# A change to a kernel

A Trainium2 kernel in raw Bass. Each change is traced through the code before it is run; then its result is given, and at the end why.

## The inputs

From the reference program:

~~~python
kernel_name = 'mk_hybrid_d1_jaxref_r8_09f96b'
~~~

The reference program's inputs, by name, type and shape:

~~~text
L0_attn_a_x: float32 [4, 256, 256]
L0_attn_a_w_dq: float32 [192, 256]
L0_attn_a_w_uq: float32 [256, 192]
L0_attn_a_w_dkv: float32 [64, 256]
L0_attn_a_w_uk: float32 [256, 64]
L0_attn_a_w_uv: float32 [256, 64]
L0_attn_a_w_qr: float32 [1024, 192]
L0_attn_a_w_kr: float32 [1024, 256]
L0_attn_a_w_out: float32 [256, 256]
L0_attn_b_Wq: float32 [256, 256]
L0_attn_b_Wk: float32 [256, 64]
L0_attn_b_Wv: float32 [256, 64]
L0_attn_b_Wo: float32 [256, 256]
L0_ffn_router_w: float32 [8, 256]
L0_ffn_Wg: float32 [8, 688, 256]
L0_ffn_Wu: float32 [8, 688, 256]
L0_ffn_Wd: float32 [8, 256, 688]
~~~

## The kernel

This version passes the check below. Parts that the changes do not touch are left out, as marked.

~~~python
import math
from contextlib import ExitStack
import numpy as np
import concourse.bass as bass
from concourse import mybir
F32 = mybir.dt.float32
BF16 = mybir.dt.bfloat16
U16 = mybir.dt.uint16
I32 = mybir.dt.int32
U32 = mybir.dt.uint32
ALU = mybir.AluOpType
ACT = mybir.ActivationFunctionType
AX = mybir.AxisListType.X
P = 128
B, S, D = 4, 256, 256
T = B * S
NT = T // P
KD = D // P
EPS = 1e-5
HA, HDA, RD, CQ, CKV = 16, 16, 64, 192, 64
# ... lines 21 to 24 left out
CQH = CQ // 2
RA = 96
PARTS = 3
# ... lines 28 to 30 left out
E, I, TOPK = 8, 688, 2
IH = I // 2
GU = 2 * I
CH = [115, 115, 115, 115, 114, 114]
CO = [0, 115, 230, 345, 460, 574]
ROUTED = T * TOPK
SLOTS_T = (ROUTED - E) // P + E
SLOTS = SLOTS_T * P
def shape_constants():
    def bf16(x):
        return (np.ascontiguousarray(x, dtype=np.float32).view(np.uint32) >> 16).astype(np.uint16)
# ... lines 42 to 52 left out
    masks = np.stack([np.concatenate([none, diag], 1), np.concatenate([diag.T, none], 1)], 1)
    sel = np.arange(PARTS * 32)[:, None] % 32 == np.arange(32)[None, :]
    tri = q[:, None] < q[None, :]
    e = np.arange(E, dtype=np.float32)
    small = np.concatenate([
        e,
        np.repeat(e[:, None], E, 1).T.reshape(-1) * P,
        (e[None, :] < e[:, None]).astype(np.float32).reshape(-1),
        np.arange(24, dtype=np.float32),
    ]).astype(np.float32)
# ... lines 63 to 69 stand in the diff
        def sb(name, shape, dt):
            return ctx.enter_context(nc.sbuf_tensor(name, shape, dt))
        def sem(name):
            return ctx.enter_context(nc.semaphore(name))
        wgu = sb("wgu", [P, E * KD * GU], F32)
        R1 = sb("R1", [P, E * 6 * D], F32)
        R2 = sb("R2", [P, 6144], F32)
        xres = sb("xres", [P, NT, D], F32)
        XN = sb("XN", [P, NT * D], F32)
        xnT = sb("xnT", [P, KD, T], F32)
# ... lines 80 to 85 left out
        ident = sb("ident_sb", [P, P], F32)
# ... lines 87 to 89 left out
        xn = XN[:, :].rearrange("p (t d) -> p t d", t=NT)
# ... lines 91 to 121 left out
        nmax = XN[:, 1536:1600].rearrange("p (q h) -> p q h", q=2)
        nrem = XN[:, 1600:1664].rearrange("p (q h) -> p q h", q=2)
        rec = XN[:, 1664:1672].rearrange("p (q j) -> p q j", q=2)
        nparts = XN[:, 1672:1768].bitcast(BF16).rearrange("p (q n h) -> p q n h", q=2, n=PARTS)
# ... lines 126 to 128 left out
        bst = stat[:, 0:NT * 6].rearrange("p (t n) -> p t n", t=NT)
        mv = stat[:, 48:48 + NT * 2].rearrange("p (t n) -> p t n", t=NT)
        var = stat[:, 64:72]
        std = stat[:, 72:80]
        rstd = stat[:, 80:88]
        slot = stat[:, 88:104].bitcast(I32)
        w01 = sb("w01", [P, 2, NT], F32)
# ... lines 136 to 141 left out
        yo = R2[:, o:o + 512].rearrange("p (n d) -> p n d", n=2); o += 512
        rw = R2[:, o:o + KD * E].rearrange("p (k e) -> p k e", k=KD); o += KD * E
# ... lines 144 to 151 left out
        ntl = R2[:, o:o + E]; o += E
        base = R2[:, o:o + E]; o += E
        posb = R2[:, o:o + 64].rearrange("p (t e) -> p t e", t=NT); o += 64
        slf = R2[:, o:o + 16]; o += 16
        ecm = R2[0:1, o:o + 24 * 7].rearrange("p (i e) -> p i e", e=7); o += 168
        eidf = R2[0:1, o:o + 24]; o += 24
        eid = R2[0:1, o:o + 24].bitcast(I32); o += 24
        dlt = R2[:, o:o + NT]; o += NT
        ex1 = R2[:, o:o + NT]; o += NT
        den = R2[:, o:o + NT]; o += NT
# ... lines 162 to 167 stand in the diff
        qsb = [st[0:RBZ, 0:HB * S // 2].bitcast(BF16).rearrange("p (h s) -> p h s", h=HB) for st in heads_b]
        ksb = [st[0:RBZ, HB * S // 2:].bitcast(BF16).rearrange("p (h s) -> p h s", h=KVB) for st in heads_b]
        vall = R2[:, 5120:5120 + NT * 64].rearrange("p (t n) -> p t n", t=NT)
        rtb = PTR[:, 0:2048].rearrange("p (m c a s) -> p m c a s", m=2, c=2, a=2)
        rsb = PTR[:, 2048:3072].rearrange("p (m a s) -> p m a s", m=2, a=2)
        rem = XN[:, 0:512].rearrange("p (a s) -> p a s", a=2)
        qparts = XN[:, 512:2048].bitcast(BF16).rearrange("p (m n a s) -> p m n a s", m=2, n=PARTS, a=2)
# ... lines 175 to 250 stand in the diff
            return (GB, (lambda h: qsb[b % 2][:, h, :]), (lambda h: ksb[b % 2][:, h // 4, :]), (lambda h: h // 4), HDB,
                    SCALE_B, wob)
# ... lines 253 to 255 left out
        def banks(l, g, shifted):
            first = 3 * (g % 2) if l == 0 else 0 if shifted else 3
            return BK[first:first + 3]
        def scores_tensor(l, b, g):
            s = AT[l]
            G, q, k, v, hd, scale, wo = heads(l, b)
            bank = banks(l, g, False)
            if g == 0 and l == 0:
                if b == 0:
                    nc.tensor.wait_ge(PA["evac_v"], 2 * len(BY_V))
                    nc.tensor.wait_ge(PA["evac_s"], 2 * len(BY_S))
                nc.tensor.wait_ge(PA["placed_k"], b * PLACED_K + PLACED_K)
                nc.tensor.wait_ge(s["placed"], b * PLACED_A + PLACED_A)
            if g == 0 and l == 2:
                if b == 0:
                    nc.tensor.wait_ge(PB["vall"], 1)
                    nc.tensor.wait_ge(PB["prod"], B + 1)
                nc.tensor.wait_ge(s["placed"], b * PLACED_B + PLACED_B)
            if g == G // 2 and l == 2:
                nc.tensor.wait_ge(PB["placed_2"], b * PLACED_B + PLACED_B)
            def free(i):
                if l == 2:
                    later(nc.tensor, s["maxima"], max(3 * (b * G + g - 1) + i + 1, 0))
                    if i == 2 and g == 0:
                        later(nc.tensor, s["max_e"], b)
                elif i == 0 and g >= 2:
                    nc.tensor.wait_ge(s["maxima"], b * 3 * G + 3 * (g - 1))
# ... lines 283 to 303 left out
            nc.tensor.wait_ge(s["lo"], b + 1)
# ... lines 305 to 315 left out
                nc.tensor.wait_ge(s["max_e"], b + 1)
            def free(i):
                if l == 2:
                    later(nc.tensor, s["exps"], max(3 * (b * G + g - 1) + i + 1, 0))
                elif i == 0 and g < 2:
                    nc.tensor.wait_ge(s["maxima"], (b + 1) * 3 * G)
                elif i == 0:
                    nc.tensor.wait_ge(s["exps"], b * 3 * G + 3 * (g - 1))
# ... lines 324 to 350 left out
            nc.tensor.wait_ge(s["exps"], b * 3 * G + 3 * (g + 1))
            later(nc.tensor, s["pv_e"], b * G + g)
            if g == (2 if l else 0):
                later(nc.tensor, s["added"], b)
            if g == 0 and l == 0:
                nc.tensor.wait_ge(PA["evac_s"], (b + 1) * len(BY_S))
            elif g == 0:
                nc.tensor.wait_ge(s["values"], b + 1)
# ... lines 359 to 370 left out
            nc.tensor.wait_ge(s["pv_e"], b * G + g + 1)
# ... lines 372 to 377 left out
        def all_t_tensor(l, b):
            s = AT[l]
            G = heads(l)[0]
            nc.tensor.wait_ge(s["divided"], b * G + G)
            for kk in range(KD):
                for t in range(2):
                    last = nc.tensor.transpose(BK[7][:, (2 * kk + t) * P:(2 * kk + t + 1) * P],
                                               otok[:, t, kk * P:(kk + 1) * P], ident[:, :])
            last.then_inc(s["all_t"], 1)
        def project_tensor(l, b):
            s = AT[l]
            G, wo = heads(l)[0], heads(l)[6]
            nc.tensor.wait_ge(s["all_e"], b + 1)
            if l == 2 and b < B - 1:
                nc.tensor.wait_ge(s["pv_e"], (b + 1) * G + 2)
            for t in range(2):
                for kk in range(KD):
                    last = nc.tensor.matmul(BK[6][:, t * D:(t + 1) * D], oT[:, kk, t * P:(t + 1) * P], wo[:, kk, :],
                                            start=kk == 0, stop=kk == KD - 1)
            last.then_inc(s["projected"], 1)
        def add_vector(l, b):
# ... lines 399 to 401 left out
            nc.vector.tensor_tensor(xb, xb, BK[6][:, :].rearrange("p (q d) -> p q d", q=2), ALU.add).then_inc(s["added"], 1)
        def maxima_vector(l, b, g):
            s = AT[l]
            G = heads(l)[0]
            bank = banks(l, g, False)
            nc.vector.wait_ge(s["scores"], b * 3 * G + 3 * g + 1)
            nc.vector.tensor_reduce(nmax[:, 0, 4 * g:4 * g + 4], bank[0][:, :].rearrange("p (n s) -> p n s", n=4),
                                    AX, ALU.max, negate=True).then_inc(s["maxima"], 1)
            for i in range(2):
                nc.vector.wait_ge(s["scores"], b * 3 * G + 3 * g + 2 + i)
                nc.vector.tensor_reduce(nmax[:, 1, 4 * g + 2 * i:4 * g + 2 * i + 2],
                                        bank[1 + i][:, :].rearrange("p (n s) -> p n s", n=2),
                                        AX, ALU.max, negate=True).then_inc(s["maxima"], 1)
        def parts_vector(l, b):
            s = AT[l]
            G = heads(l)[0]
# ... lines 418 to 429 stand in the diff
            n = b * heads(l)[0] + g
            nc.vector.wait_ge(s["pv"], n + 1)
            later(nc.vector, s["out_t"], max(n - 1, 0))
            nc.vector.tensor_copy(oun[:, g % 2, :], BK[6][:, 0:S]).then_inc(s["pv_e"], 1)
        def divide_vector(l, b, g):
            s = AT[l]
# ... lines 436 to 443 stand in the diff
                                    tt[:, :, :, 0:hd], rec[:, :, :, None].broadcast_to([P, 2, 4, hd]),
                                    ALU.mult).then_inc(s["divided"], 1)
        def max_scalar(l, b):
            s = AT[l]
            nc.scalar.wait_ge(s["max_t"], b + 1)
            nc.scalar.activation(nTs[b % 2][:, :], BK[5 if l else 7][0:PARTS * 32, :].bitcast(BF16)[:, 0:S],
                                 ACT.Copy).then_inc(s["max_e"], 1)
        def exps_scalar(l, b, g):
            s = AT[l]
            G, scale = heads(l)[0], heads(l)[5]
            n = b * G + g
            for i in range(3):
                nc.scalar.wait_ge(s["shifted"], 3 * n + i + 1)
                if i == 0:
                    later(nc.scalar, s["pv"], max(n - 1, 0))
                nc.scalar.activation(PT[:, g % 2, i, :], banks(l, g, True)[i][:, :], ACT.Exp, scale=scale).then_inc(s["exps"], 1)
        def out_scalar(l, b):
            s = AT[l]
            nc.scalar.wait_ge(s["all_t"], b + 1)
            nc.scalar.activation(oT[:, :, :], BK[7][:, :].rearrange("p (k s) -> p k s", k=KD), ACT.Copy).then_inc(s["all_e"], 1)
        def attend_a_tensor(b):
            max_tensor(0, b)
            nc.tensor.wait_ge(AT[0]["max_e"], b + 1)
            if 0 < b < B - 1:
                nc.tensor.wait_ge(PA["evac_v"], (b + 2) * len(BY_V))
                nc.tensor.wait_ge(PA["evac_s"], (b + 2) * len(BY_S))
# ... lines 470 to 521 left out
        def attend_b_vector():
# ... lines 523 to 525 left out
            for n in range(RUN + 3):
                b, g = n // GB, n % GB
                ahead = scores_in(n)
# ... lines 529 to 558 left out
        def wait_item(eng, b, i):
            if i in BY_V:
                eng.wait_ge(PA["evac_v"], b * len(BY_V) + BY_V.index(i) + 1)
# ... lines 562 to 567 stand in the diff
                if i >= 6:
                    wait_item(nc.tensor, b, i - 6)
                elif b == 1:
                    wait_item(nc.tensor, 0, i + 6 if i else 12)
                elif b > 1 and i == 0:
                    nc.tensor.wait_ge(AT[0]["maxima"], b * 3 * GA)
                if i == 0:
                    ops = [(bk[0:CQH, m * S:(m + 1) * S], wdq[:, kk, m * CQH:(m + 1) * CQH], xb[kk], kk)
                           for m in range(2) for kk in range(KD)]
                elif i == 1:
                    ops = [(bk[0:CKV, 0:S], wdkv[:, kk, :], xb[kk], kk) for kk in range(KD)]
                elif i < 6:
                    ops = [(bk[:, a * S:(a + 1) * S], wkr[:, kk, ((i - 2) * 2 + a) * P:((i - 2) * 2 + a + 1) * P], xb[kk], kk)
                           for a in range(2) for kk in range(KD)]
                elif i == 6:
                    ops = [(bk[:, m * S:(m + 1) * S], wuq[:, kk, m * P:(m + 1) * P], cqT[:, kk, :], kk)
                           for m in range(2) for kk in range(2)]
                elif i == 7:
                    wait_item(nc.tensor, b, 1)
                    ops = [(bk[:, m * S:(m + 1) * S], wuk[:, m * P:(m + 1) * P], ckvT[:, :], None) for m in range(2)]
                elif i == 8:
                    ops = [(bk[:, m * D:(m + 1) * D], ckvT[:, m * P:(m + 1) * P], wuv[:, :], None) for m in range(2)]
                else:
                    ops = [(bk[:, a * S:(a + 1) * S], wqr[:, kk, ((i - 9) * 2 + a) * P:((i - 9) * 2 + a + 1) * P], cqT[:, kk, :], kk)
                           for a in range(2) for kk in range(2)]
                for dst, w, r, kk in ops:
                    last = nc.tensor.matmul(dst, w, r, start=kk in (0, None), stop=kk in (1, None))
# ... lines 595 to 600 left out
                    nc.vector.tensor_copy(ckvT[:, :], bk[0:CKV, 0:S]).then_inc(PA["evac_v"], 1)
# ... lines 602 to 634 left out
                nc.gpsimd.tensor_tensor(dst[:, 1, :], t[:, 0, 1, :], t[:, 1, 0, :], ALU.add).then_inc(PA["summed"], 1)
# ... lines 636 to 651 left out
        def project_b_tensor():
            s = PB
            for i in range(B + 1):
                bk = BK[i % 2]
                if i >= 2:
                    nc.tensor.wait_ge(s["prod"], i - 1)
                for a in range(2):
                    if i >= 1:
                        for kk in range(KD):
                            last = nc.tensor.matmul(bk[:, a * S:(a + 1) * S], wqb[:, kk, a * P:(a + 1) * P],
                                                    xnT[:, kk, (i - 1) * S:i * S], start=kk == 0, stop=kk == KD - 1)
                    else:
                        for b in range(B):
                            for kk in range(KD):
                                last = nc.tensor.matmul(bk[32 * b:32 * b + 32, a * S:(a + 1) * S],
# ... lines 667 to 669 left out
                last.then_inc(s["item"], 1)
            for t in range(NT):
                for kk in range(KD):
                    last = nc.tensor.matmul(BK[2][:, t * 64:(t + 1) * 64], xnT[:, kk, t * P:(t + 1) * P],
                                            wkvb[:, kk, 64:128], start=kk == 0, stop=kk == KD - 1)
            last.then_inc(s["item"], 1)
        def project_b_vector():
            s = PB
            def split(i):
                hi, mid, lo = (qparts[:, i % 2, n, :, :] for n in range(PARTS))
                rs = rsb[:, i % 2, :, :]
                nc.vector.wait_ge(s["summed"], i + 1)
                if i == 2:
# ... lines 683 to 694 stand in the diff
                table = rope if i >= 1 else ropek
                nc.vector.wait_ge(s["item"], i + 1)
                if i >= 2:
                    nc.vector.wait_ge(s["summed"], i - 1)
                nc.vector.tensor_tensor(rtb[:, i % 2, 0, :, :], bk, table[:, 0, None, :].broadcast_to([P, 2, S]), ALU.mult)
                nc.vector.tensor_tensor(rtb[:, i % 2, 1, :, :], bk, table[:, 1, None, :].broadcast_to([P, 2, S]),
                                        ALU.mult).then_inc(s["prod"], 1)
# ... lines 702 to 704 left out
            nc.vector.wait_ge(s["stored0"], 16 * 2)
            nc.vector.wait_ge(s["stored1"], 16 * 2)
        def project_b_gpsimd():
            s = PB
            for i in range(B + 1):
                m = i % 2
                nc.gpsimd.wait_ge(s["prod"], i + 1)
                if i >= 2:
                    nc.gpsimd.wait_ge(s["lo"], i - 1)
                nc.gpsimd.tensor_tensor(rsb[:, m, 0, :], rtb[:, m, 0, 0, :], rtb[:, m, 1, 1, :], ALU.subtract)
                nc.gpsimd.tensor_tensor(rsb[:, m, 1, :], rtb[:, m, 0, 1, :], rtb[:, m, 1, 0, :], ALU.add).then_inc(s["summed"], 1)
            nc.gpsimd.wait_ge(s["summed"], B + 1)
            nc.gpsimd.memset(heads_b[1][64:RBZ, :], 0.0).then_inc(s["zeroed"], 1)
# ... lines 718 to 727 left out
        def store_b_scalar():
            for i in range(B + 1):
                nc.scalar.wait_ge(PB["lo"], i + 1)
                for b in range(B) if i == 0 else [i - 1]:
                    if i == 0:
                        dst, src, stored = k_d[b], qparts[32 * b:32 * b + 32, 0, :, :, :], PB["stored_k"]
                    else:
                        dst, src, stored = q_d[b], qparts[:, i % 2, :, :, :], PB[f"stored{i % 2}"]
                    nc.scalar.dma_start(dst.rearrange("(m i) h s -> (i h) m s", i=HDB // 2),
                                        src.rearrange("p n a s -> p (n a) s")).then_inc(stored, 16)
        def place_b_sync(b):
# ... lines 739 to 746 left out
            for half in range(2):
                if b >= 2:
                    nc.sync.wait_ge(AT[2]["shifted"], (b - 2) * 3 * GB + (half + 1) * 3 * GB // 2)
# ... lines 750 to 757 left out
        def route_tensor(l):
            s = FF[l]
            for t in range(NT):
                for kk in range(KD):
                    last = nc.tensor.matmul(BK[7][:, t * E:(t + 1) * E], xnT[:, kk, t * P:(t + 1) * P], rw[:, kk, :],
                                            start=kk == 0, stop=kk == KD - 1)
            last.then_inc(s["logits"], 1)
            nc.tensor.wait_ge(s["count"], 1)
            for t in range(NT + 1):
                for u in range(t + 1) if t < NT else range(NT):
                    if t < NT:
                        lhsT = tri if u == t else onesb
                        stop = u == t
                    else:
                        lhsT, stop = onesb, u == NT - 1
# ... lines 773 to 788 stand in the diff
            v.tensor_tensor(dlt, mx[:, :, 1], mx[:, :, 0], ALU.subtract).then_inc(s["dlt"], 1)
            link(*[v.max_index(mi[:, t, :], mx[:, t, :], lg[:, t, :]) for t in range(NT)])
            link(v.tensor_copy(idf, mi[:, :, 0:2].rearrange("p t k -> p k t")))
            link(*[v.tensor_tensor(oh[:, k, :, :], small[:, None, 0:E].broadcast_to([P, NT, E]),
                                   idf[:, k, :, None].broadcast_to([P, NT, E]), ALU.is_equal) for k in range(TOPK)])
            v.tensor_tensor(cnt.rearrange("p (t e) -> p t e", t=NT), oh[:, 0, :, :], oh[:, 1, :, :], ALU.add).then_inc(s["count"], 1)
            v.wait_ge(s["exp1"], 1)
            link(v.tensor_scalar_add(den, ex1, 1.0))
            link(v.reciprocal(w01[:, 0, :], den))
            link(v.tensor_tensor(w01[:, 1, :], ex1, w01[:, 0, :], ALU.mult))
            v.wait_ge(s["rank1"], 1)
# ... lines 800 to 810 left out
            v.tensor_copy(slot, slf).then_inc(s["slot"], 1)
            link(v.tensor_tensor(ecm, small[0:1, 136:160, None].broadcast_to([1, 24, 7]),
                                 base[0:1, None, 1:E].broadcast_to([1, 24, 7]), ALU.is_ge))
            link(v.tensor_reduce(eidf, ecm, AX, ALU.add))
            v.tensor_copy(eid, eidf).then_inc(s["eid"], 1)
        def route_scalar(l):
            s = FF[l]
            nc.scalar.wait_ge(s["dlt"], 1)
            nc.scalar.activation(ex1, dlt, ACT.Exp).then_inc(s["exp1"], 1)
# ... lines 820 to 825 stand in the diff
            for t in range(NT):
                for k in range(TOPK):
# ... lines 828 to 845 stand in the diff
            later(nc.tensor, s["x_e"], i)
            for kk in range(KD):
                last = nc.tensor.transpose(BK[6][:, kk * P:(kk + 1) * P], xs[:, p, kk * P:(kk + 1) * P], ident[:, :])
            last.then_inc(s["x_t"], 1)
        def expert_of(i):
            return nc.tensor.value_load(eid[0:1, bass.ds(i, 1)], min_val=0, max_val=E - 1)
        def tile_up(l, i, n, p, e):
            s = FF[l]
            nc.tensor.wait_ge(s["x_e"], i + 1)
            for half in range(2):
                later(nc.tensor, s["hid"], 2 * i)
                for gu in range(2):
                    for kk in range(KD):
                        last = nc.tensor.matmul(BK[2 * half + gu][:, 0:IH], xsT[:, p, kk, :],
                                                wgu[:, bass.ds(e * (KD * GU) + (kk * GU + gu * I + half * IH), IH)],
                                                start=kk == 0, stop=kk == KD - 1)
                    last.then_inc(s["gu"], 1)
        def tile_hidden(l, i, n, p):
# ... lines 864 to 867 left out
            for c in range(6):
                last = nc.tensor.transpose(BK[4 + c // 4][0:CH[c], (c % 4) * P:(c % 4 + 1) * P],
# ... lines 870 to 872 left out
        def tile_down(l, i, n, p, e):
# ... lines 874 to 876 left out
            later(nc.tensor, s["y_e"], i)
            for c in range(6):
                last = nc.tensor.matmul(BK[7][:, 0:D], hT[0:CH[c], p, c, :],
# ... lines 880 to 940 left out
        def experts_scalar(l):
# ... lines 942 to 957 left out
            tile_scalar_2(l, SLOTS_T - 1, (SLOTS_T - 1) // 2, 0)
            tile_scalar_y(l, SLOTS_T - 1, (SLOTS_T - 1) // 2, 0)
        def experts_vector(l):
            tile_vector(l, 0, 0, 0)
            with nc.vector.Fori(0, (SLOTS_T - 1) // 2) as r:
                tile_vector(l, 2 * r + 1, r, 1)
                tile_vector(l, 2 * r + 2, r + 1, 0)
        def experts_sync(l):
            s = FF[l]
# ... lines 967 to 1010 stand in the diff
        @block.sync
# ... lines 1012 to 1018 stand in the diff
            for dst, src in ((wdq, "wdq"), (wdkv, "wdkv"), (wkr, "wkr"), (wuq, "wuq"), (wuk, "wuk"), (wuv, "wuv"),
                             (wqr, "wqr"), (woa, "woa")):
                sp.dma_start(dst, dr[src]).then_inc(s_wa, 16)
            sp.wait_ge(s_wa, 16 * 8)
            for e in range(3):
                load_gate_up(e)
            for dst, src in ((wqb[:, :, :], "wqb"), (wkvb[:, :, :], "wkvb"), (wob[:, :, :], "wob")):
                sp.dma_start(dst, dr[src].rearrange("(k p) n -> p k n", p=P)).then_inc(s_wb, 16)
            sp.wait_ge(s_init, INIT)
            for b in range(B):
                place_a_sync(b)
            sp.wait_ge(AT[0]["shifted"], (B - 1) * 3 * GA)
            sp.wait_ge(PA["placed_k"], B * PLACED_K)
            sp.wait_ge(AT[0]["placed"], B * PLACED_A)
            wdv = R1[:, :].rearrange("p (e m) -> p e m", e=E)
            for e in range(E):
                sp.dma_start(wdv[0:CH[0], e, 0:4 * D], dr["wd4"][e]).then_inc(s_wd, 16)
                sp.dma_start(wdv[0:CH[5], e, 4 * D:6 * D], dr["wd2"][e]).then_inc(s_wd, 16)
            sp.wait_ge(AT[0]["pv"], (B - 1) * GA)
            for e in range(3, E):
                if e == 5:
                    sp.wait_ge(AT[0]["shifted"], B * 3 * GA)
# ... lines 1041 to 1046 stand in the diff
            sp.dma_start(ropek, dr["rope_k"]).then_inc(s_const, 16)
            place_b_sync(0)
            for b in range(1, B):
                place_b_sync(b)
            sp.wait_ge(AT[2]["shifted"], (B - 1) * 3 * GB)
            for e in range(6, E):
# ... lines 1053 to 1062 stand in the diff
            pool.memset(PTR[:, :], 0.0).then_inc(s_init, 1)
            pool.memset(vaug[:, :], 1.0).then_inc(s_init, 1)
            pool.memset(vaug2, 1.0).then_inc(s_init, 1)
            pool.memset(R1[0:32, 0:2 * HA * S], 0.0).then_inc(s_init, 1)
            pool.memset(room(ODD, 2 * HA * S)[0:32, :], 0.0).then_inc(s_init, 1)
            pool.wait_ge(s_init, INIT)
# ... lines 1069 to 1086 stand in the diff
            project_a_vector(1)
            for b in range(B):
                maxima_a_vector(b)
                if 0 < b < B - 1:
# ... lines 1091 to 1110 stand in the diff
            act.wait_ge(s_init, INIT)
            project_a_scalar(0)
            project_a_scalar(1)
# ... lines 1114 to 1128 left out
            norm_scalar(3)
            route_scalar(3)
            experts_scalar(3)
# ... lines 1132 to 1139 stand in the diff
            for b in range(B):
                for g in range(GA):
                    if g == 2 and b > 0:
# ... lines 1143 to 1145 left out
                if 0 < b < B - 1:
                    project_a_tensor(b + 1)
# ... lines 1148 to 1166 stand in the diff
    import concourse.bacc as bacc
    from concourse.bass_utils import run_bass_kernel_spmd
    a = {n: np.asarray(v) for n, v in inputs.items()}
# ... lines 1170 to 1173 left out
    def chunked(w, k):
        return w.T.reshape(k, -1, w.shape[0]).transpose(1, 0, 2)
    def even_odd(w, h):
        return w.reshape(D, h, HDB // 2, 2).transpose(0, 3, 2, 1).reshape(D, -1)
    down = a["L0_ffn_Wd"].transpose(0, 2, 1)
# ... lines 1179 to 1194 left out
    dr = {n: nc.dram_tensor(f"in_{n}", v.shape, mybir.dt.from_np(v.dtype), kind="ExternalInput").ap()
# ... lines 1196 to 1200 left out
~~~

## The check

Each version is built for the chip and then run in the instruction-level simulator with its race detector on. The run must end, and the outputs must be finite and agree with the reference within bounds. A version can fail by a data race, a semaphore race, a deadlock, NaN or inf, wrong values, a read of memory that it has not written, or a refusal by the build. The simulator fills memory that was never written with NaN and refuses most reads of bytes that still belong to an earlier tile. The race detector takes semaphore waits and drains, with what follows from them, as order. Queue order serves between TensorE's matmuls and transposes, except in the row-tile case below; on another engine it does not order a compute instruction's write after an earlier compute instruction's read, whatever the distance. It also counts as data races, when nothing orders them, two engines on one PSUM bank and 32-partition quadrant, reads included; two matmuls from different row tiles of one tiling mode into one bank and quadrant; and two Pool instructions in which different Q7 cores both read or both write the same 16 partitions, the cores being counted from each operand's start partition. A wait on an engine's compute instruction covers its earlier compute instructions. Most reads of SBUF or PSUM bytes last written under another tensor's name are refused, padding included.

## Change 1, to the kernel above

~~~diff
--- before.py
+++ after.py
@@ -63,7 +63,9 @@
     small = np.broadcast_to(small, (P, small.size)).copy()
     return {"rope_a": rope_a, "rope_b": rope_b, "rope_k": rope_k, "masks": bf16(masks), "sel": bf16(sel), "tri": bf16(tri),
             "ident": np.eye(P, dtype=np.float32), "identb": bf16(np.eye(P)),
-            "onesb": bf16(np.ones((P, P))), "small": small}
+            "onesb": bf16(np.ones((P, P))), "small": small,
+            "ids": (np.arange(TOPK * NT)[None, :] * P + q[:, None]).astype(np.int32),
+            "unused": (TOPK * T + np.arange(SLOTS)[:, None]).astype(np.int32)}
 def build_hybrid(nc, dr, out):
     ctx = ExitStack()
     with ctx:
@@ -162,6 +164,8 @@
         tri = R2[:, o:o + 64].bitcast(BF16); o += 64
         onesb = R2[:, o:o + 64].bitcast(BF16); o += 64
         small = R2[:, o:o + 160]; o += 160
+        ids = R2[:, o:o + 16].bitcast(I32); o += 16
+        rows = R2[:, o:o + 2].bitcast(I32); o += 2
         assert o <= 6144, o
         yg = PTR[:, 0:2048].rearrange("p (n k d) -> p n k d", n=4, k=2)
         heads_b = [room(6 * KD * GU, (HB + KVB) * S // 2), R2[:, 0:(HB + KVB) * S // 2]]
@@ -175,76 +179,89 @@
         ropek = R2[:, 5632:6144].rearrange("p (c s) -> p c s", c=2)
         BK = [ctx.enter_context(nc.psum_tensor(f"bank{i}", [P, 512], F32)) for i in range(8)]
         xs_d = nc.dram_tensor("slots_in", [SLOTS, D], F32, kind="Internal").ap()
-        ys_d = nc.dram_tensor("slots_out", [SLOTS, D], F32, kind="Internal").ap()
+        y_d = nc.dram_tensor("rows_out", [TOPK * T + SLOTS, D], F32, kind="Internal").ap()
+        rows_d = {l: nc.dram_tensor(f"row_of_slot{l}", [SLOTS, 1], I32, kind="Internal").ap() for l in (1, 3)}
         q_d = nc.dram_tensor("q_parts", [B, PARTS * HDB, HB, S], BF16, kind="Internal").ap()
         k_d = nc.dram_tensor("k_parts", [B, PARTS * HDB, KVB, S], BF16, kind="Internal").ap()
         s_const = sem("s_const")
-        s_x = sem("s_x")
+        s_x = [sem(f"s_x{b}") for b in range(B)]
         s_wa = sem("s_wa")
         s_wb = sem("s_wb")
         s_wgu = sem("s_wgu")
         s_wd = sem("s_wd")
+        s_rows = sem("s_rows")
         s_zero = sem("s_zero")
         s_init = sem("s_init")
         s_out = sem("s_out")
+        s_own = sem("s_own")
         def named(prefix, names):
             return {n: sem(f"{prefix}_{n}") for n in names.split()}
-        LN = [named(f"ln{l}", "own vareps root normed transposed evac_s evac_v") for l in range(4)]
-        AN = ("placed values scores maxima hi rest mid lo max_t max_e shifted exps pv pv_e out_t recips "
+        LN = [named(f"ln{l}", "vareps root normed transposed evac") for l in range(4)]
+        AN = ("placed values scores maxima lo max_t max_e shifted exps pv pv_e out_t "
               "divided all_t all_e projected added")
         AT = {0: named("at0", AN), 2: named("at2", AN)}
         PA = named("pa", "item evac_s evac_v summed placed_k")
-        PB = named("pb", "placed_2 item prod summed hi rest mid lo stored_k stored0 stored1 zeroed vall")
-        FN = ("own consts logits count rank1 "
+        PB = named("pb", "placed_2 item prod summed lo stored_k stored0 stored1 zeroed vall")
+        FN = ("consts logits count rank1 "
               "slot eid dlt exp1 scatter xs0 xs1 x_t x_e gu silu hid hid_t hte_v hte_s "
-              "down y_e ys0 ys1 g0 g1 g2 g3 added")
+              "down y_e row0 row1 rows ys0 ys1 g0 g1 g2 g3 added")
         FF = {1: named("ff1", FN), 3: named("ff3", FN)}
         def later(eng, sem, count):
             if not (isinstance(count, int) and count == 0):
                 eng.wait_ge(sem, count)
-        def norm_vector(l, x_ready):
+        own = [0]
+        def link(*ops):
+            for op in ops:
+                op.then_inc(s_own, 1)
+            own[0] += len(ops)
+            nc.vector.wait_ge(s_own, own[0])
+        def stats_vector(l, b, x_ready=None):
             s = LN[l]
-            for t in range(NT):
-                if x_ready is not None:
-                    nc.vector.wait_ge(*x_ready(t))
-                nc.vector.bn_stats(bst[:, t, :], xres[:, t, :]).then_inc(s["own"], 1)
-            for t in range(NT):
-                nc.vector.wait_ge(s["own"], t + 1)
-                nc.vector.bn_aggr(mv[:, t, :], bst[:, t, :]).then_inc(s["own"], 1)
-            nc.vector.wait_ge(s["own"], 2 * NT)
-            nc.vector.tensor_scalar_add(var, mv[:, :, 1], EPS).then_inc(s["vareps"], 1)
-            nc.vector.wait_ge(s["root"], 1)
-            nc.vector.reciprocal(rstd, std).then_inc(s["own"], 1)
-            nc.vector.wait_ge(s["own"], 2 * NT + 1)
-            for t in range(NT):
-                nc.vector.tensor_scalar(xn[:, t, :], xres[:, t, :], mv[:, t, 0:1], rstd[:, t:t + 1],
-                                        ALU.subtract, ALU.mult).then_inc(s["normed"], 1)
-            for t in range(1, NT, 2):
-                nc.vector.wait_ge(s["transposed"], t + 1)
-                nc.vector.tensor_copy(xnT[:, :, t * P:(t + 1) * P],
-                                      BK[t % 4][:, 0:KD * P].rearrange("p (k s) -> p k s", k=KD)
-                                      ).then_inc(s["evac_v"], 1)
+            v = nc.vector
+            tiles = range(2 * b, 2 * b + 2)
+            if x_ready is not None:
+                v.wait_ge(*x_ready)
+            link(*[v.bn_stats(bst[:, t, :], xres[:, t, :]) for t in tiles])
+            link(*[v.bn_aggr(mv[:, t, :], bst[:, t, :]) for t in tiles])
+            v.tensor_scalar_add(var[:, 2 * b:2 * b + 2], mv[:, 2 * b:2 * b + 2, 1], EPS).then_inc(s["vareps"], 1)
+        def normed_vector(l, b):
+            s = LN[l]
+            v = nc.vector
+            v.wait_ge(s["root"], b + 1)
+            link(v.reciprocal(rstd[:, 2 * b:2 * b + 2], std[:, 2 * b:2 * b + 2]))
+            for t in range(2 * b, 2 * b + 2):
+                last = v.tensor_scalar(xn[:, t, :], xres[:, t, :], mv[:, t, 0:1], rstd[:, t:t + 1],
+                                       ALU.subtract, ALU.mult)
+                last.then_inc(s["normed"], 1)
+        def root_scalar(l, b):
+            s = LN[l]
+            nc.scalar.wait_ge(s["vareps"], b + 1)
+            nc.scalar.activation(std[:, 2 * b:2 * b + 2], var[:, 2 * b:2 * b + 2], ACT.Sqrt).then_inc(s["root"], 1)
+        def evac_scalar(l, b):
+            s = LN[l]
+            nc.scalar.wait_ge(s["transposed"], b + 1)
+            nc.scalar.activation(xnT[:, :, b * S:(b + 1) * S], BK[b][:, :].rearrange("p (k s) -> p k s", k=KD),
+                                 ACT.Copy).then_inc(s["evac"], 1)
+        def norm_tensor(l, b):
+            s = LN[l]
+            nc.tensor.wait_ge(s["normed"], 2 * b + 2)
+            for k in range(KD):
+                for t in range(2):
+                    last = nc.tensor.transpose(BK[b][:, k * S + t * P:k * S + (t + 1) * P],
+                                               xn[:, 2 * b + t, k * P:(k + 1) * P], ident[:, :])
+            last.then_inc(s["transposed"], 1)
+        def norm_vector(l, ahead):
+            for b in range(B + 1):
+                if b < B:
+                    stats_vector(l, b, ahead(b))
+                if b >= 1:
+                    normed_vector(l, b - 1)
         def norm_scalar(l):
-            s = LN[l]
-            nc.scalar.wait_ge(s["vareps"], 1)
-            nc.scalar.activation(std, var, ACT.Sqrt).then_inc(s["root"], 1)
-            for t in range(0, NT, 2):
-                nc.scalar.wait_ge(s["transposed"], t + 1)
-                nc.scalar.activation(xnT[:, :, t * P:(t + 1) * P],
-                                     BK[t % 4][:, 0:KD * P].rearrange("p (k s) -> p k s", k=KD),
-                                     ACT.Copy).then_inc(s["evac_s"], 1)
-        def norm_tensor(l):
-            s = LN[l]
-            for t in range(NT):
-                nc.tensor.wait_ge(s["normed"], t + 1)
-                if t >= 4:
-                    nc.tensor.wait_ge(s["evac_v" if t % 2 else "evac_s"], (t - 4) // 2 + 1)
-                for k in range(KD):
-                    last = nc.tensor.transpose(BK[t % 4][:, k * P:(k + 1) * P], xn[:, t, k * P:(k + 1) * P], ident[:, :])
-                last.then_inc(s["transposed"], 1)
-        def wait_normed(eng, l):
-            eng.wait_ge(LN[l]["evac_s"], NT // 2)
-            eng.wait_ge(LN[l]["evac_v"], NT // 2)
+            for b in range(B + 1):
+                if b < B:
+                    root_scalar(l, b)
+                if b >= 1:
+                    evac_scalar(l, b - 1)
         def heads(l, b=0):
             if l == 0:
                 return GA, (lambda h: qst[b % 2][:, h, :]), (lambda h: kst[b % 2][:, h, :]), (lambda h: h), HDA, SCALE_A, woa
@@ -418,12 +435,9 @@
             nh = 4 * G
             nc.vector.wait_ge(s["maxima"], (b + 1) * 3 * G)
             later(nc.vector, s["max_t"], b)
-            nc.vector.tensor_copy(nparts[:, :, 0, 0:nh], nmax[:, :, 0:nh]).then_inc(s["hi"], 1)
-            nc.vector.wait_ge(s["hi"], b + 1)
-            nc.vector.tensor_tensor(nrem[:, :, 0:nh], nmax[:, :, 0:nh], nparts[:, :, 0, 0:nh], ALU.subtract).then_inc(s["rest"], 1)
-            nc.vector.wait_ge(s["rest"], b + 1)
-            nc.vector.tensor_copy(nparts[:, :, 1, 0:nh], nrem[:, :, 0:nh]).then_inc(s["mid"], 1)
-            nc.vector.wait_ge(s["mid"], b + 1)
+            link(nc.vector.tensor_copy(nparts[:, :, 0, 0:nh], nmax[:, :, 0:nh]))
+            link(nc.vector.tensor_tensor(nrem[:, :, 0:nh], nmax[:, :, 0:nh], nparts[:, :, 0, 0:nh], ALU.subtract))
+            link(nc.vector.tensor_copy(nparts[:, :, 1, 0:nh], nrem[:, :, 0:nh]))
             nc.vector.tensor_tensor(nparts[:, :, 2, 0:nh], nrem[:, :, 0:nh], nparts[:, :, 1, 0:nh], ALU.subtract).then_inc(s["lo"], 1)
         def pv_vector(l, b, g):
             s = AT[l]
@@ -436,8 +450,7 @@
             G, hd = heads(l)[0], heads(l)[4]
             tt = BK[7][:, 0:S].rearrange("p (q j c) -> p q j c", q=2, c=32)
             nc.vector.wait_ge(s["out_t"], b * G + g + 1)
-            nc.vector.reciprocal(rec[:, :, :], tt[:, :, :, hd]).then_inc(s["recips"], 1)
-            nc.vector.wait_ge(s["recips"], b * G + g + 1)
+            link(nc.vector.reciprocal(rec[:, :, :], tt[:, :, :, hd]))
             if g == 0:
                 later(nc.vector, s["all_t"], b)
             nc.vector.tensor_tensor(otok[:, :, 4 * g * hd:4 * (g + 1) * hd].rearrange("p q (j c) -> p q j c", j=4),
@@ -562,6 +575,8 @@
             else:
                 eng.wait_ge(PA["evac_s"], b * len(BY_S) + BY_S.index(i) + 1)
         def project_a_tensor(b):
+            if b < 2:
+                nc.tensor.wait_ge(LN[0]["evac"], B)
             xb = [xnT[:, kk, bass.ds(b * S, S)] for kk in range(KD)]
             for i in range(ITEMS):
                 bk = BK[i % 6]
@@ -683,12 +698,9 @@
                     nc.vector.wait_ge(s["stored_k"], 16 * B)
                 elif i > 2:
                     nc.vector.wait_ge(s[f"stored{i % 2}"], 16)
-                nc.vector.tensor_copy(hi, rs).then_inc(s["hi"], 1)
-                nc.vector.wait_ge(s["hi"], i + 1)
-                nc.vector.tensor_tensor(rem[:, :, :], rs, hi, ALU.subtract).then_inc(s["rest"], 1)
-                nc.vector.wait_ge(s["rest"], i + 1)
-                nc.vector.tensor_copy(mid, rem[:, :, :]).then_inc(s["mid"], 1)
-                nc.vector.wait_ge(s["mid"], i + 1)
+                link(nc.vector.tensor_copy(hi, rs))
+                link(nc.vector.tensor_tensor(rem[:, :, :], rs, hi, ALU.subtract))
+                link(nc.vector.tensor_copy(mid, rem[:, :, :]))
                 nc.vector.tensor_tensor(lo, rem[:, :, :], mid, ALU.subtract).then_inc(s["lo"], 1)
             for i in range(B + 1):
                 bk = BK[i % 2][:, :].rearrange("p (a s) -> p a s", a=2)
@@ -773,16 +785,10 @@
                     last = nc.tensor.matmul(BK[6][:, t * E:(t + 1) * E], lhsT[:, :], cnt[:, u * E:(u + 1) * E],
                                             start=u == 0, stop=stop)
             last.then_inc(s["rank1"], 1)
-        owned = {1: 0, 3: 0}
         def route_vector(l):
             s = FF[l]
             v = nc.vector
-            def link(*ops):
-                for op in ops:
-                    op.then_inc(s["own"], 1)
-                owned[l] += len(ops)
-                v.wait_ge(s["own"], owned[l])
-            v.wait_ge(s["consts"], 16 * 4)
+            v.wait_ge(s["consts"], 16 * 5)
             v.wait_ge(s["logits"], 1)
             link(v.tensor_copy(lg, BK[7][:, 0:NT * E].rearrange("p (t e) -> p t e", t=NT)))
             link(*[v.max(mx[:, t, :], lg[:, t, :]) for t in range(NT)])
@@ -820,6 +826,7 @@
         def scatter_gpsimd(l):
             s = FF[l]
             nc.gpsimd.wait_ge(s["slot"], 1)
+            nc.gpsimd.wait_ge(s["consts"], 16 * 5)
             nc.gpsimd.wait_ge(LN[l]["normed"], NT)
             if l == 1:
                 nc.gpsimd.wait_ge(s_zero, 16)
@@ -828,18 +835,30 @@
                     nc.gpsimd.indirect_dma_start(
                         xs_d[:, :], bass.IndirectOffsetOnAxis(ap=slot[:, k * NT + t:k * NT + t + 1], axis=0),
                         xn[:, t, :], None).then_inc(s["scatter"], 16)
+            nc.gpsimd.wait_ge(s_rows, 16 * 2)
+            for t in range(NT):
+                for k in range(TOPK):
+                    nc.gpsimd.indirect_dma_start(
+                        rows_d[l][:, :], bass.IndirectOffsetOnAxis(ap=slot[:, k * NT + t:k * NT + t + 1], axis=0),
+                        ids[:, k * NT + t:k * NT + t + 1], None).then_inc(s["rows"], 16)
         def load_tile(l, i, n, p):
             s = FF[l]
             nc.sync.dma_start(xs[:, p, :], xs_d[bass.ds(i * P, P), :]).then_inc(s[f"xs{p}"], 16)
-        def store_tile(l, i, n, p):
-            s = FF[l]
-            nc.sync.wait_ge(s["y_e"], i + 1)
-            nc.sync.dma_start(ys_d[bass.ds(i * P, P), :], yo[:, p, :]).then_inc(s[f"ys{p}"], 16)
-        def tile_sync(l, i, n, p, load=True):
-            if load:
-                nc.sync.wait_ge(FF[l]["x_t"], i + 1)
-                load_tile(l, i + 2, n + 1, p)
-            store_tile(l, i - 2, n - 1, p)
+        def tile_sync(l, i, n, p):
+            nc.sync.wait_ge(FF[l]["x_t"], i + 1)
+            load_tile(l, i + 2, n + 1, p)
+        def load_rows(l, i, p):
+            nc.gpsimd.dma_start(rows[:, p:p + 1], rows_d[l][bass.ds(i * P, P), :]).then_inc(FF[l][f"row{p}"], 16)
+        def tile_gpsimd(l, i, n, p, nxt=True):
+            s = FF[l]
+            g = nc.gpsimd
+            g.wait_ge(s[f"row{p}"], 16 * (n + 1))
+            g.wait_ge(s["y_e"], i + 1)
+            g.indirect_dma_start(y_d[:, :], bass.IndirectOffsetOnAxis(ap=rows[:, p:p + 1], axis=0),
+                                 yo[:, p, :], None).then_inc(s[f"ys{p}"], 16)
+            if nxt:
+                g.wait_ge(s[f"ys{p}"], 16 * (n + 1))
+                load_rows(l, i + 2, p)
         def tile_transpose(l, i, n, p):
             s = FF[l]
             nc.tensor.wait_ge(s[f"xs{p}"], 16 * (n + 1))
@@ -967,44 +986,49 @@
             nc.sync.wait_ge(s["scatter"], 16 * TOPK * NT)
             load_tile(l, 0, 0, 0)
             load_tile(l, 1, 0, 1)
-            for i in range(2):
-                nc.sync.wait_ge(s["x_t"], i + 1)
-                load_tile(l, i + 2, 1, i)
-            with nc.sync.Fori(1, (SLOTS_T - 3) // 2) as r:
+            with nc.sync.Fori(0, (SLOTS_T - 3) // 2) as r:
                 tile_sync(l, 2 * r, r, 0)
                 tile_sync(l, 2 * r + 1, r, 1)
             tile_sync(l, SLOTS_T - 3, (SLOTS_T - 3) // 2, 0)
-            for i in range(SLOTS_T - 2, SLOTS_T + 2):
-                store_tile(l, i - 2, i // 2 - 1, i % 2)
-        def gather_gpsimd(l):
-            s = FF[l]
-            nc.gpsimd.wait_ge(s["ys0"], 16 * ((SLOTS_T + 1) // 2))
-            nc.gpsimd.wait_ge(s["ys1"], 16 * (SLOTS_T // 2))
+        def experts_gpsimd(l):
+            s = FF[l]
+            nc.gpsimd.wait_ge(s["rows"], 16 * TOPK * NT)
+            load_rows(l, 0, 0)
+            load_rows(l, 1, 1)
+            for i in range(SLOTS_T):
+                tile_gpsimd(l, i, i // 2, i % 2, nxt=i + 2 < SLOTS_T)
+        def fetch_sync(l):
+            s = FF[l]
+            nc.sync.wait_ge(s["ys0"], 16 * ((SLOTS_T + 1) // 2))
+            nc.sync.wait_ge(s["ys1"], 16 * (SLOTS_T // 2))
+            rows = y_d[0:TOPK * T, :].rearrange("(k t p) d -> t p k d", k=TOPK, p=P)
             for t in range(NT):
                 if t >= 4:
-                    nc.gpsimd.wait_ge(s["added"], t - 3)
-                for k in range(TOPK):
-                    nc.gpsimd.indirect_dma_start(
-                        yg[:, t % 4, k, :], None, ys_d[:, :],
-                        bass.IndirectOffsetOnAxis(ap=slot[:, k * NT + t:k * NT + t + 1], axis=0)
-                    ).then_inc(s[f"g{t % 4}"], 16)
-        def combine_vector(l):
-            s = FF[l]
-            for t in range(NT):
-                nc.vector.wait_ge(s[f"g{t % 4}"], 32 * (t // 4 + 1))
-                nc.vector.scalar_tensor_tensor(out=xres[:, t, :], in0=yg[:, t % 4, 0, :], scalar=w01[:, 0, t:t + 1],
-                                               in1=xres[:, t, :], op0=ALU.mult, op1=ALU.add).then_inc(s["own"], 1)
-                owned[l] += 1
-                nc.vector.wait_ge(s["own"], owned[l])
-                nc.vector.scalar_tensor_tensor(out=xres[:, t, :], in0=yg[:, t % 4, 1, :], scalar=w01[:, 1, t:t + 1],
-                                               in1=xres[:, t, :], op0=ALU.mult, op1=ALU.add).then_inc(s["added"], 1)
+                    nc.sync.wait_ge(s["added"], t - 3)
+                nc.sync.dma_start(yg[:, t % 4, :, :], rows[t]).then_inc(s[f"g{t % 4}"], 16)
+                if l == 3 and t >= 4:
+                    output_sync(t - 4)
+        def output_sync(t):
+            nc.sync.wait_ge(FF[3]["added"], t + 1)
+            nc.sync.dma_start(out[t * P:(t + 1) * P, :], xres[:, t, :]).then_inc(s_out, 16)
+        def combine_vector(l, b):
+            s = FF[l]
+            v = nc.vector
+            for t in range(2 * b, 2 * b + 2):
+                v.wait_ge(s[f"g{t % 4}"], 16 * (t // 4 + 1))
+                link(v.scalar_tensor_tensor(out=xres[:, t, :], in0=yg[:, t % 4, 0, :], scalar=w01[:, 0, t:t + 1],
+                                                      in1=xres[:, t, :], op0=ALU.mult, op1=ALU.add))
+                v.scalar_tensor_tensor(out=xres[:, t, :], in0=yg[:, t % 4, 1, :], scalar=w01[:, 1, t:t + 1],
+                                       in1=xres[:, t, :], op0=ALU.mult, op1=ALU.add).then_inc(s["added"], 1)
+            return s["added"], 2 * b + 2
         def load_gate_up(e):
             nc.sync.dma_start(wgu[:, e * KD * GU:(e + 1) * KD * GU].rearrange("p (k n) -> p k n", k=KD),
                               dr["wgu"][e].rearrange("(k p) n -> p k n", p=P)).then_inc(s_wgu, 16)
         def route_consts_sync(l):
             s = FF[l]
             nc.sync.wait_ge(AT[l - 1]["projected"], B)
-            for dst, src in ((tri.bitcast(U16), "tri"), (onesb.bitcast(U16), "onesb"), (small, "small"), (rw, "rw")):
+            for dst, src in ((tri.bitcast(U16), "tri"), (onesb.bitcast(U16), "onesb"), (small, "small"), (rw, "rw"),
+                             (ids, "ids")):
                 nc.sync.dma_start(dst, dr[src]).then_inc(s["consts"], 16)
         INIT = 5
         block = ctx.enter_context(nc.Block())
@@ -1012,7 +1036,7 @@
         def _(sp):
             xd = dr["x"].rearrange("(t p) d -> p t d", p=P)
             for t in range(0, NT, 2):
-                sp.dma_start(xres[:, t:t + 2, :], xd[:, t:t + 2, :]).then_inc(s_x, 16)
+                sp.dma_start(xres[:, t:t + 2, :], xd[:, t:t + 2, :]).then_inc(s_x[t // 2], 16)
             for dst, src in ((ident[:, :], "ident"), (identb[:, :].bitcast(U16), "identb"), (masks[:, :, :].bitcast(U16), "masks"),
                              (sel[:, :].bitcast(U16), "sel"), (rope[:, :, :], "rope_a")):
                 sp.dma_start(dst, dr[src]).then_inc(s_const, 16)
@@ -1041,6 +1065,7 @@
                 load_gate_up(e)
             route_consts_sync(1)
             experts_sync(1)
+            fetch_sync(1)
             sp.wait_ge(PA["evac_v"], B * len(BY_V))
             sp.dma_start(rope[:, :, :], dr["rope_b"]).then_inc(s_const, 16)
             sp.wait_ge(FF[1]["eid"], 1)
@@ -1053,10 +1078,9 @@
                 load_gate_up(e)
             route_consts_sync(3)
             experts_sync(3)
-            od = out.rearrange("(t p) d -> p t d", p=P)
-            for t in range(NT):
-                sp.wait_ge(FF[3]["added"], t + 1)
-                sp.dma_start(od[:, t, :], xres[:, t, :]).then_inc(s_out, 16)
+            fetch_sync(3)
+            for t in range(NT - 4, NT):
+                output_sync(t)
             sp.wait_ge(s_out, 16 * NT)
         @block.gpsimd
         def _(pool):
@@ -1069,18 +1093,20 @@
             pool.wait_ge(s_wa, 16 * 8)
             pool.dma_start(xs_d.rearrange("(n p) d -> p n d", p=P),
                            PTR[:, None, 0:D].broadcast_to([P, SLOTS_T, D])).then_inc(s_zero, 16)
+            for l in (1, 3):
+                pool.dma_start(rows_d[l], dr["unused"]).then_inc(s_rows, 16)
             for b in range(B):
                 project_a_gpsimd(b)
             scatter_gpsimd(1)
-            gather_gpsimd(1)
+            experts_gpsimd(1)
             pool.wait_ge(AT[0]["pv"], B * GA)
             pool.memset(vaug[:, :], 1.0).then_inc(s_init, 1)
             project_b_gpsimd()
             scatter_gpsimd(3)
-            gather_gpsimd(3)
+            experts_gpsimd(3)
         @block.vector
         def _(dve):
-            norm_vector(0, lambda t: (s_x, 16 * 4))
+            norm_vector(0, lambda b: (s_x[b], 16))
             dve.memset(nparts[:, :, :, :], 0.0)
             dve.wait_ge(s_const, 16 * 5)
             project_a_vector(0)
@@ -1091,20 +1117,20 @@
                     project_a_vector(b + 1)
                 attend_a_vector(b)
             add_vector(0, B - 1)
-            norm_vector(1, lambda t: (AT[0]["added"], B))
+            norm_vector(1, lambda b: (AT[0]["added"], B))
             route_vector(1)
             experts_vector(1)
             dve.wait_ge(FF[1]["gu"], 4 * SLOTS_T)
             dve.memset(heads_b[0][64:RBZ, :], 0.0).then_inc(PB["zeroed"], 1)
-            combine_vector(1)
-            norm_vector(2, lambda t: (FF[1]["added"], t + 1))
+            norm_vector(2, lambda b: combine_vector(1, b))
             dve.wait_ge(s_const, 16 * 7)
             project_b_vector()
             attend_b_vector()
-            norm_vector(3, lambda t: (AT[2]["added"], B))
+            norm_vector(3, lambda b: (AT[2]["added"], B))
             route_vector(3)
             experts_vector(3)
-            combine_vector(3)
+            for b in range(B):
+                combine_vector(3, b)
         @block.scalar
         def _(act):
             norm_scalar(0)
@@ -1132,8 +1158,8 @@
         @block.tensor
         def _(pe):
             pe.wait_ge(s_const, 16 * 5)
-            norm_tensor(0)
-            wait_normed(pe, 0)
+            for b in range(B):
+                norm_tensor(0, b)
             pe.wait_ge(s_wa, 16 * 8)
             project_a_tensor(0)
             project_a_tensor(1)
@@ -1148,19 +1174,22 @@
                 attend_a_tensor(b)
             all_t_tensor(0, B - 1)
             project_tensor(0, B - 1)
-            norm_tensor(1)
-            wait_normed(pe, 1)
-            pe.wait_ge(FF[1]["consts"], 16 * 4)
+            for b in range(B):
+                norm_tensor(1, b)
+            pe.wait_ge(LN[1]["evac"], B)
+            pe.wait_ge(FF[1]["consts"], 16 * 5)
             route_tensor(1)
             experts_tensor(1)
-            norm_tensor(2)
-            wait_normed(pe, 2)
+            for b in range(B):
+                norm_tensor(2, b)
+            pe.wait_ge(LN[2]["evac"], B)
             pe.wait_ge(s_wb, 16 * 3)
             project_b_tensor()
             attend_b_tensor()
-            norm_tensor(3)
-            wait_normed(pe, 3)
-            pe.wait_ge(FF[3]["consts"], 16 * 4)
+            for b in range(B):
+                norm_tensor(3, b)
+            pe.wait_ge(LN[3]["evac"], B)
+            pe.wait_ge(FF[3]["consts"], 16 * 5)
             route_tensor(3)
             experts_tensor(3)
 def kernel(**inputs):
~~~

### Trace

1. Hunks in order.
 - Constants: adds `ids` [128,16] and `unused` [2944,1], both int32.
 - R2: adds `ids` (16 columns) and `rows` (2 columns).
 - DRAM and semaphores: `ys_d` becomes `y_d` of 2048+2944 rows; adds `rows_d` for layers 1 and 3, `s_x[b]`, `s_rows`, `s_own`; drops several private semaphores.
 - Norm: rewritten per batch `b`, two tiles each, using BK[0..3], `evac` done wholly by ScalarE; the vector side loses its evacuation.
 - `parts_vector`, `divide_vector`, `split`: private semaphores replaced by `link` on `s_own`.
 - `project_a_tensor`: wait on `LN[0]["evac"]`.
 - Routing: `consts` counts 5 DMAs; `rows_d` is filled through `slot`.
 - Experts: sync only loads; Pool scatters `yo` into `y_d`; sync fetches into `yg`; combine goes per batch; output is interleaved.
 - Blocks: the calls are adapted to these.

2. Index check. SLOTS_T = (2048-8)//128+8 = 23, SLOTS = 2944. `ids` column k*8+t on partition q holds (k*8+t)*128+q, from 0 to 2047. `unused` holds 2048 to 4991, and `y_d` has 4992 rows. All 2944 destinations are distinct, as the Trainium skill's DMA page demands of indices within one indirect scatter. `rearrange("(k t p) d -> t p k d")` gives rows[t] as [128,2,256], matching `yg[:, t % 4, :, :]`. This closes.

3. `rows_d` order. Pool issues two `unused` copies on `s_rows` and waits 32, the full count, before scattering `ids`; 16 scatters raise `rows` to 256, and `wait_ge(s["rows"], 16 * TOPK * NT)` = 256 precedes `load_rows`. `ids` is read after `wait_ge(s["consts"], 16 * 5)`, and five DMAs feed that. This closes.

4. Pool expert loop.
 - Tile 0: row0 >= 16, y_e >= 1, scatter; then ys0 >= 16 and load rows for tile 2.
 - Tile 10: p=0, n=5, row0 >= 96, y_e >= 11, then ys0 >= 96.
 - Tile 22: p=0, n=11, row0 >= 192, no reload.
 - `fetch_sync` needs ys0 >= 16*12 and ys1 >= 16*11, which are the issued counts.
 - The reuse of `yo` by the scalar side depends on lines left out, whose `ys` counts are unchanged here.

5. Sync expert loop. The Fori runs r = 0..9, loading tiles 2 to 21; the tail call with i=20 loads tile 22. With the two first loads that is 23 tiles. This closes.

6. Fetch and combine. `g{t%4}` rises by 16 per fetch and combine waits 16*(t//4+1). Fetch t=4 waits added >= 1, meaning tile 0 is combined. Could layer 2 deadlock? VectorE combines tiles 0-3 before its first `root` wait, so sync moves on. Output: t=4..7 sends tiles 0..3 and the block sends 4..7, eight in total; `s_out` = 128. This closes.

7. Does layer 3's scatter into `y_d` race with layer 1's fetch? The `g` waits in `combine_vector(1, b)` precede the VectorE chain to `slot` of layer 3, which Pool awaits. Closed by `nc.gpsimd.wait_ge(s["slot"], 1)`.

8. `link`: each call raises `s_own` by the number of operations and waits the running total, on one engine, in Python order. A wait for the total cannot be met early. The new norm's bst to mv and mv to var reads sit behind links, and `rstd` behind the link on `reciprocal`. The `root` wait covers `std`. This closes.

9. The removed vector evacuation took waits with it. The old `norm_vector` ended with, for t = 1, 3, 5, 7, `nc.vector.wait_ge(s["transposed"], t + 1)`. At t=7 that made VectorE wait until PE had transposed all eight tiles. The new function ends at `normed_vector(l, b - 1)` with b=4, whose last instructions are `tensor_scalar` on tiles 6 and 7. VectorE now has no wait on `transposed` or `evac` there. What VectorE writes next therefore needs checking.

10. In the vector block:
 `norm_vector(0, lambda b: (s_x[b], 16))`
 `dve.memset(nparts[:, :, :, :], 0.0)`
 `dve.wait_ge(s_const, 16 * 5)`
 `nparts` is `XN[:, 1664:1768].bitcast(BF16)` in shape terms; the printed end is 1768 and the start 1664. `xn` is a view of the same XN, with tile t at columns 256t to 256t+255. Tile 6 is 1536 to 1791. So the memset overwrites 104 columns inside tile 6 on all 128 partitions.

11. Who reads tile 6? `norm_tensor(0, 3)` waits `normed` >= 8 and transposes `xn[:, 2 * b + t, k * P:(k + 1) * P]`, for b=3, t=0. Columns 1536-1663 are k=0 and 1664-1791 are k=1, so the k=1 transpose reads 1664-1767. `normed` reaches 8 only when tile 7's `tensor_scalar` completes, immediately before the memset in VectorE's stream.

12. Can anything order the two? PE's wait gives tensor_scalar before transpose. The memset carries no increment and follows the last `normed` increment, so PE does not wait for it before those transposes. VectorE's only wait before the memset within the tail is `root` >= 4 plus the reciprocal's link, both earlier than those transposes. `s_const` is waited after the memset and comes from input DMAs. The pair is unordered on every schedule.

13. Consequences: VectorE has only one tile between tile 6's write and the memset, while PE must wait for tile 7 and do k=0 first. The zeros may well land before the transpose and corrupt `xnT` for batch 3. There is likewise no wait between `tensor_scalar` on tile 6 and the memset over the same bytes.

14. Remaining places with the lost wait. After `norm_vector(2)`, `project_b_vector` waits `item`, which PE raises after `LN[2]["evac"]` >= 4, so XN and PTR reuse is covered. After `norm_vector(1)` and (3), `route_vector` waits `logits`, which follows `evac`. In layer 0, the later uses of XN wait on scores, which follow the `evac` wait in `project_a_tensor`. Only the memset is exposed.

15. Weighing: routing, fetch and combine counts close. The unordered memset against PE's transpose of XN columns 1664-1767 is certain and arises in the first norm, before any numeric comparison. Wrong values would follow from it, but the detector should report the conflict first. Forecast: a data race in SBUF.

Verdict before the run: it fails with a data race (chance of passing: 3 in 100).

### Result

The version failed with a data race.

~~~text
RaceCondition: Single-core race (core 0)
WRITE(XN) without proper synchronization with prior op WRITE(XN) which is DVE instruction #31, but this WRITE is only synchronized with DVE instructions through #30.
Prior Instruction I-1203 : DVE TensorScalarPtr wait:S[s_own]>=20 out=[dt.float32@XN_set+1536:[[2048, 128], [1, 256]]] in=[dt.float32@xres_set+1536:[[2048, 128], [1, 256]], dt.float32@stat_set+60:[[112, 128], [1, 1]], dt.float32@stat_set+86:[[112, 128], [1, 1]]] op0=AluOpType.subtract reverse0=False op1=AluOpType.mult reverse1=False apply_transpose=False is_tensor_scalar_addr=False is_scalar_tensor_tensor=False is_tensor_tensor_scan=False negate_second_output=False  update:S[ln0_normed]++1
Current Instruction I-1205 : DVE Memset out=[dt.uint32@XN_set+1672:[[2048, 128], [1, 96]]] mode=Const constant=0 
~~~

## Trying a fix

Steps 9 to 13 hold. The message names the write pair: I-1203 is `tensor_scalar` on tile 6, XN columns 1536 to 1791; I-1205 is the memset of `nparts`, 96 words from 1672, known ordered only through instruction 30, not 31. VectorE must wait for layer 0's last transposes, which cover both writer and reader.

~~~diff
--- before.py
+++ after.py
@@ -1108,4 +1108,5 @@
         def _(dve):
             norm_vector(0, lambda b: (s_x[b], 16))
+            dve.wait_ge(LN[0]["transposed"], B)
             dve.memset(nparts[:, :, :, :], 0.0)
             dve.wait_ge(s_const, 16 * 5)
~~~

PE raises `transposed` to B only after waiting for `normed` 8, so the new wait orders both tile writes and PE's reads before the memset. It cannot deadlock: those transposes need only input DMAs and earlier VectorE work. The other three norms are followed by waits on `logits` or `item`. The remaining risk is a second fault in the new row scatter, the fetch or left-out lines; their printed counts close, so a pass is likely. Chance of passing: 77 in 100.

The patched version passed the check.

The pass confirms that the added wait cures the fault: it orders the memset after the `tensor_scalar` writes and after the transposes. It gives up only the overlap of the memset with those transposes. No second fault showed; the patched version was not run on a chip.

One line of the deadlock argument is false: "need only input DMAs and earlier VectorE work". They also need ScalarE's `root` activations, which do not depend on the memset. "Steps 9 to 13 hold" is too broad as well: steps 10 and 11 give wrong column numbers, corrected below.

## Why change 1 failed

The rule that decides comes from the message: VectorE's queue order alone did not order this write after its earlier write. Before the change, `wait_ge(s["transposed"], t + 1)` at t = 7 stood between them, through PE's wait on `normed`.

A chip could be harmed: nothing orders the memset after TensorE's reads of tile 6, and zeros there corrupt `xnT` for batch 3 (not run). For the VectorE pair alone harm is not settled.

The trace in hindsight. Steps 9 to 12 decided it, apart from the numbers corrected below. The message names the pair that step 13 gave only second place, the two VectorE writes; the transpose pair is not named, though the repair orders both.

False: step 10, "the start 1664" and "104 columns"; `nparts` starts at 1672 and covers 96. Step 11, "reads 1664-1767": the k=1 transpose reads 1664 to 1791, and the overlap is 1672 to 1767. Step 15, "columns 1664-1767", repeats it.

Step 4 rested on left-out lines for `yo` reuse. The pass of the patched version settles, for the checker, the routing, fetch and combine counts and step 14's claim for the norms of layers 1 to 3. For the later layer-0 uses of XN the pass tests nothing, since the added wait comes before them; there the claim rests on the waits on `scores`.

To carry over. When an evacuation moves to another engine, list the waits that leave the first engine with it, and check that engine's later accesses that they ordered, above all its writes into memory aliased by tiles that another engine may still be reading or that it has just written itself.
